# Ordering of the layer-0 feature split at the hand-over from the first adjacency pass to the second

A Trainium2 kernel in raw Bass, reviewed for correctness before it was run.

## The reference

~~~python
import numpy as np
import jax
import jax.numpy as jnp
def _softmax(x, axis=-1):
    return jax.nn.softmax(x, axis=axis)
def _gelu(x):
    return jax.nn.gelu(x, approximate=True)
def _silu(x):
    return jax.nn.silu(x)
def _sigmoid(x):
    return jax.nn.sigmoid(x)
def _layernorm(x, axis=-1, eps=1e-05):
    m = jnp.mean(x, axis=axis, keepdims=True)
    v = jnp.var(x, axis=axis, keepdims=True)
    return (x - m) / jnp.sqrt(v + eps)
def _scatter_add(tgt, idx, src, axis=0):
    return tgt.at[idx].add(src)
def _segment_sum(src, seg, n):
    return jax.ops.segment_sum(src, seg, n)
kernel_name = 'mk_adj_resnorm_d2_adj_r2_b7542e'
def setup_inputs(seed: int=0):
    np.random.seed(seed)
    _w = jnp.asarray
    def _rec_inputs():
        import jax
        import jax.numpy as jnp
        _gk = jax.random.key(seed)
        x = -0.000929 + 1 * jax.random.normal(jax.random.fold_in(_gk, 1), (8192, 128), jnp.float32)
        _w = (1.0 + jnp.arange(8192, dtype=jnp.float32)) ** (-0.5)
        _w = _w / _w.mean()
        _pij = jnp.clip(0.000488281 * _w[:, None] * _w[None, :], 0.0, 1.0)
        _a = jax.random.uniform(jax.random.fold_in(_gk, 2), (8192, 8192)) < _pij
        _a = jnp.logical_or(_a, jnp.eye(8192, dtype=bool))
        _af = _a.astype(jnp.float32)
        _af = _af * jax.random.uniform(jax.random.fold_in(_gk, 3), (8192, 8192), jnp.float32, 0.05, 1)
        adj = _af
        return (x, adj)
    x, adj = _rec_inputs()
    def _L0_gnn_setup():
        import jax, jax.numpy as jnp
        import numpy as np
        EPS = 1e-06
        key = jax.random.key(seed)
        k1, k2, k3 = jax.random.split(key, 3)
        N, F_IN, F_OUT = (4096, 128, 128)
        x = jax.random.normal(k1, (N, F_IN), dtype=jnp.float32)
        adj = jax.random.uniform(k2, (N, N), dtype=jnp.float32)
        stdv = 1.0 / np.sqrt(F_OUT)
        weight = jax.random.uniform(k3, (F_IN, F_OUT), dtype=jnp.float32, minval=-stdv, maxval=stdv)
        return {'x': x, 'adj': adj, 'weight': weight}
    _L0_gnn_all = _L0_gnn_setup()
    _L0_gnn_in = {k: v for k, v in _L0_gnn_all.items() if k in ('weight',)}
    del _L0_gnn_all
    def _L1_gnn_setup():
        import jax, jax.numpy as jnp
        import numpy as np
        N, DIM = (8192, 128)
        def _gru_cell(x, h, W_ih, W_hh, b_ih, b_hh):
            gi = x @ W_ih.T + b_ih
            gh = h @ W_hh.T + b_hh
            i_r, i_z, i_n = jnp.split(gi, 3, axis=-1)
            h_r, h_z, h_n = jnp.split(gh, 3, axis=-1)
            r = jax.nn.sigmoid(i_r + h_r)
            z = jax.nn.sigmoid(i_z + h_z)
            n = jnp.tanh(i_n + r * h_n)
            return (1.0 - z) * n + z * h
        key = jax.random.key(seed)
        ks = jax.random.split(key, 8)
        states = jax.random.normal(ks[0], (N, DIM), dtype=jnp.float32)
        adj = jax.random.uniform(ks[1], (N, N), dtype=jnp.float32)
        s = 1.0 / np.sqrt(DIM)
        W_msg = jax.random.uniform(ks[2], (DIM, DIM), minval=-s, maxval=s, dtype=jnp.float32)
        b_msg = jax.random.uniform(ks[3], (DIM,), minval=-s, maxval=s, dtype=jnp.float32)
        W_ih = jax.random.uniform(ks[4], (3 * DIM, DIM), minval=-s, maxval=s, dtype=jnp.float32)
        W_hh = jax.random.uniform(ks[5], (3 * DIM, DIM), minval=-s, maxval=s, dtype=jnp.float32)
        b_ih = jax.random.uniform(ks[6], (3 * DIM,), minval=-s, maxval=s, dtype=jnp.float32)
        b_hh = jax.random.uniform(ks[7], (3 * DIM,), minval=-s, maxval=s, dtype=jnp.float32)
        return {'states': states, 'adj': adj, 'W_msg': W_msg, 'b_msg': b_msg, 'W_ih': W_ih, 'W_hh': W_hh, 'b_ih': b_ih, 'b_hh': b_hh}
    _L1_gnn_all = _L1_gnn_setup()
    _L1_gnn_in = {k: v for k, v in _L1_gnn_all.items() if k in ('W_msg', 'b_msg', 'W_ih', 'W_hh', 'b_ih', 'b_hh')}
    del _L1_gnn_all
    return {'x': x, 'adj': adj, 'L0_gnn_weight': _L0_gnn_in['weight'], 'L1_gnn_W_msg': _L1_gnn_in['W_msg'], 'L1_gnn_b_msg': _L1_gnn_in['b_msg'], 'L1_gnn_W_ih': _L1_gnn_in['W_ih'], 'L1_gnn_W_hh': _L1_gnn_in['W_hh'], 'L1_gnn_b_ih': _L1_gnn_in['b_ih'], 'L1_gnn_b_hh': _L1_gnn_in['b_hh']}
def reference(x, adj, L0_gnn_weight, L1_gnn_W_msg, L1_gnn_b_msg, L1_gnn_W_ih, L1_gnn_W_hh, L1_gnn_b_ih, L1_gnn_b_hh):
    import jax
    import jax.numpy as jnp
    def _L0_gnn_ref(x, adj, weight):
        import jax, jax.numpy as jnp
        import numpy as np
        EPS = 1e-06
        N = adj.shape[0]
        a_tilde = adj + jnp.eye(N, dtype=adj.dtype)
        d_inv_sqrt = jax.lax.rsqrt(jnp.sum(adj, axis=1) + EPS)
        adj_norm = d_inv_sqrt[:, None] * a_tilde * d_inv_sqrt[None, :]
        support = x @ weight
        return adj_norm @ support
    def _L1_gnn_ref(states, adj, W_msg, b_msg, W_ih, W_hh, b_ih, b_hh):
        import jax, jax.numpy as jnp
        import numpy as np
        N, DIM = (8192, 128)
        def _gru_cell(x, h, W_ih, W_hh, b_ih, b_hh):
            gi = x @ W_ih.T + b_ih
            gh = h @ W_hh.T + b_hh
            i_r, i_z, i_n = jnp.split(gi, 3, axis=-1)
            h_r, h_z, h_n = jnp.split(gh, 3, axis=-1)
            r = jax.nn.sigmoid(i_r + h_r)
            z = jax.nn.sigmoid(i_z + h_z)
            n = jnp.tanh(i_n + r * h_n)
            return (1.0 - z) * n + z * h
        agg = adj @ states
        msg = jax.nn.relu(agg @ W_msg.T + b_msg)
        return _gru_cell(msg, states, W_ih, W_hh, b_ih, b_hh)
    x = _layernorm(x + _L0_gnn_ref(x, adj, L0_gnn_weight), axis=-1)
    x = _layernorm(x + _L1_gnn_ref(x, adj, L1_gnn_W_msg, L1_gnn_b_msg, L1_gnn_W_ih, L1_gnn_W_hh, L1_gnn_b_ih, L1_gnn_b_hh), axis=-1)
    return x
_drawn_inputs = setup_inputs
def setup_inputs(seed=0):
    import zlib
    import numpy as np
    out = dict(_drawn_inputs(seed))
    spreads = {}
    factors = {'L1_gnn_b_msg': 8.0, 'L1_gnn_b_ih': 3.22, 'L1_gnn_b_hh': 5.087}
    for name, (base, spread) in spreads.items():
        noise = np.random.default_rng([zlib.crc32(name.encode()), seed]).standard_normal(out[name].shape)
        drawn = base * np.exp(spread * noise) if base else spread * noise
        out[name] = jnp.asarray(drawn.astype(out[name].dtype))
    for name, factor in factors.items():
        out[name] = (out[name] * factor).astype(out[name].dtype)
    return out
~~~

## The kernel before

This version failed with a data race:

~~~text
RaceCondition: Single-core race (core 0)
READ(feat0) without proper synchronization with prior op WRITE(feat0) which is Activation instruction #98, but this READ is only synchronized with Activation instructions through #97.
Prior Instruction I-8360 : ACT Activation wait:S[dinv_ready]>=16 out=[dt.float32@feat0_set+7680:[[8192, 128], [1, 128]]] in=[dt.float32@bank6_set:[[512, 128], [1, 128]], 0, dt.float32@dinv_set+60:[[64, 128], [1, 1]], 0] func=ActivationFunctionType.Copy 
Current Instruction I-8368 : ACT Activation wait:S[deg_done]>=16 out=[dt.float32r@f0_set:[[2048, 128], [256, 4], [1, 128]]] in=[dt.float32@feat0_set+7680:[[8192, 128], [1, 512]], 0, 1, 0] func=ActivationFunctionType.Copy  update:S[hi_ready]++1
~~~

~~~python
import concourse.bass as bass
from concourse import mybir
from contextlib import ExitStack
def gnn_resnorm_kernel(nc, adj_blocks, x_t, x, w0, wmsg_t, b_msg, wih_t, whh_t, b_ih, b_hh, out):
    f32, f32r = mybir.dt.float32, mybir.dt.float32r
    ALU, ACT = mybir.AluOpType, mybir.ActivationFunctionType
    D = 128
    N = x.shape[0]
    W = 512
    NT = N // W
    KC = W // 128
    LN_EPS, DEG_EPS = 1e-5, 1e-6
    def depth(k):
        return min(k, 2 if k <= 9 else 1)
    def kept_tile(i, k):
        return i <= k <= i + 2 and k - i <= depth(k)
    def early(i, k):
        return k < i or kept_tile(i, k)
    RING1 = [0, 1, 2, 3, 10, 11, 12]
    KEEP = [4, 5, 6, 7, 8, 9]
    def panel_order(P):
        low = list(range(P))
        far = [k for k in range(P + 1, NT) if not kept_tile(P, k)]
        kept = [k for k in range(P, NT) if kept_tile(P, k)]
        head, tail = low[:max(0, P - 2)], low[max(0, P - 2):]
        mixed = sorted([((j + 0.5) / len(head), 0, k) for j, k in enumerate(head)] +
                       [((j + 0.5) / len(far), 1, k) for j, k in enumerate(far)])
        body = [k for _, _, k in mixed]
        cut = max(0, min(len(body), 11 - len(kept)))
        return body[:cut] + kept + body[cut:] + tail
    T1 = [(P, k) for P in range(NT) for k in panel_order(P)]
    at1 = {t: n for n, t in enumerate(T1)}
    slot_of1, before1, loads1 = [], [], []
    held = {}
    count = {s: 0 for s in RING1 + KEEP}
    ring_n = 0
    for n, (P, k) in enumerate(T1):
        if kept_tile(P, k):
            s = min((s for s in KEEP if s not in held or T1[held[s]][1] < P),
                    key=lambda s: held.get(s, -1))
        else:
            s = RING1[ring_n % len(RING1)]
            ring_n += 1
        slot_of1.append(s)
        before1.append(held.get(s))
        count[s] += 1
        loads1.append(count[s])
        held[s] = n
    lower_at, burst_rows = {}, {}
    products = []
    for P in range(NT):
        products += [(P, k) for k in range(P)]
        burst_rows[P] = [i for i in range(P + 1) if kept_tile(i, P)]
        products += [(i, P) for i in burst_rows[P]]
    product_no = {t: n + 1 for n, t in enumerate(products)}
    first_product = {i: min((t for t in products if t[0] == i), key=lambda t: product_no[t]) for i in range(NT)}
    final_product = {i: max((t for t in products if t[0] == i), key=lambda t: product_no[t]) for i in range(NT)}
    evict_order = sorted(range(NT), key=lambda i: (final_product[i][1] if final_product[i][1] >= i else i, -i))
    evict_no = {i: n + 1 for n, i in enumerate(evict_order)}
    NACC = 4
    whole = [i for i in range(NT) if all(early(i, k) for k in range(NT))]
    rows2 = [i for i in range(NT - 1, -1, -1) if i not in whole]
    rows3 = [15, 0, 14, 1, 13, 2, 12, 3, 11, 4, 10, 5, 9, 6, 8, 7]
    T2 = [(i, k) for i in rows2 for k in range(NT - 1, -1, -1) if not early(i, k)]
    N2 = len(T2)
    end2 = {i: max(n for n, t in enumerate(T2) if t[0] == i) for i in rows2}
    start2 = {i: min(n for n, t in enumerate(T2) if t[0] == i) for i in rows2}
    T2 += [(i, k) for i in rows3 for k in range(NT - 1, -1, -1) if early(i, k)]
    NN = len(T2)
    end3 = {i: max(n for n in range(N2, NN) if T2[n][0] == i) for i in rows3}
    start3 = {i: min(n for n in range(N2, NN) if T2[n][0] == i) for i in rows3}
    gru_at, g = {}, -100
    for i in rows3:
        g = max(end3[i], g + 9)
        gru_at[i] = g
    TAIL = 18
    norm_rows = whole[::-1] + rows2
    norm_no = {i: q for q, i in enumerate(norm_rows)}
    gru_no = {i: q for q, i in enumerate(rows3)}
    def normed_row(n, d):
        return next((i for i in rows2 if end2[i] + d == n), None)
    def gru_row(n, d):
        return next((i for i in rows3 if gru_at[i] + d == n), None)
    RING2, RING3 = [0, 1, 2, 3], [0, 1, 2, 3, 13, 14]
    slot_of2, before2, loads2 = [], [], []
    held2, count2 = {}, {s: count.get(s, 0) for s in RING3}
    for n in range(NN):
        if n < N2:
            s = RING2[n % 4]
        else:
            first = (N2 % 4)
            order = [(first + j) % 4 for j in range(4)] + [13, 14]
            s = order[(n - N2) % 6]
        slot_of2.append(s)
        before2.append(held2.get(s))
        count2[s] += 1
        loads2.append(count2[s])
        held2[s] = n
    NHI = 3
    x_rows = x.rearrange("(t p) f -> p t f", p=128)
    out_rows = out.rearrange("(t p) f -> p t f", p=128)
    ctx = ExitStack()
    with ctx:
        def sb(name, shape, dt=f32, at=ctx):
            return at.enter_context(nc.sbuf_tensor(name, shape, dt))
        def sem(name):
            return ctx.enter_context(nc.semaphore(name))
        part = sb("part", [128, N])
        with ExitStack() as s:
            kept = sb("kept", [128, 8, KC, W], at=s)
        x1s = sb("x1s", [128, N // 128, 2, D], f32r)
        with ExitStack() as s:
            colsum = sb("colsum", [128, 2, KC, W], at=s)
            spare = sb("spare", [128, 1, KC, W], at=s)
        hi = sb("hi", [128, NHI, KC, W], f32r)
        with ExitStack() as s:
            feat0 = sb("feat0", [128, N // 128, D], at=s)
        tall = sb("tall", [128, W])
        xin = sb("xin", [128, 2, KC, D])
        with ExitStack() as s:
            more = sb("more", [128, 2, KC, W], at=s)
        more_lo = sb("more_lo", [128, 2, KC, W], f32r)
        x1t = sb("x1t", [128, 2, W])
        msgt = sb("msgt", [128, W])
        gr = sb("gr", [128, W])
        gz = sb("gz", [128, W])
        with ExitStack() as s:
            ring = sb("ring", [128, 4, KC, W], at=s)
        lo = sb("lo", [128, 4, KC, W], f32r)
        with ExitStack() as s:
            csum = sb("csum", [128, 2, W], at=s)
            xt = sb("xt", [128, 2, W], at=s)
        with ExitStack() as s:
            f0 = sb("f0", [128, 2, KC, 2, D], f32r, at=s)
        gn = sb("gn", [128, W])
        newt = sb("newt", [128, W])
        sb("gap", [128, 2, W])
        y = sb("y", [128, 2, KC, D])
        stats = sb("stats", [128, 2, KC, 6])
        mv = sb("mv", [128, 2, KC, 2])
        var = sb("var", [128, 2, KC, 1])
        rstd = sb("rstd", [128, 2, KC, 1])
        dege = sb("dege", [128, KC])
        dinv = sb("dinv", [128, N // 128])
        mhalf = sb("mhalf", [128, KC])
        eps_ln = sb("eps_ln", [128, KC, 1])
        ones = sb("ones", [128, 1])
        ident = sb("ident", [128, 128])
        identr = sb("identr", [128, 128], f32r)
        w0_s = sb("w0_s", [128, D])
        wmsg_s = sb("wmsg_s", [128, D])
        wih_s = sb("wih_s", [128, 3 * D])
        whh_s = sb("whh_s", [128, 3 * D])
        bmsg_s = sb("bmsg_s", [128, 1])
        bih_s = sb("bih_s", [128, 3])
        bhh_s = sb("bhh_s", [128, 3])
        brz = sb("brz", [128, 2])
        weights = [(w0_s[:, :], w0), (wmsg_s[:, :], wmsg_t), (wih_s[:, :], wih_t), (whh_s[:, :], whh_t),
                   (bmsg_s[:, :], b_msg), (bih_s[:, :], b_ih), (bhh_s[:, :], b_hh)]
        NW = len(weights)
        bank = [ctx.enter_context(nc.psum_tensor(f"bank{i}", [128, W], f32)) for i in range(8)]
        p_supp, p_deg = bank[6], bank[7]
        acc0, acc1, tr = (bank[0], bank[7]), (bank[6], bank[1]), (bank[4], bank[5])
        p_x, p_rows, p_r, p_z, p_in, p_hn = bank[4], bank[5], bank[0], bank[7], bank[2], bank[3]
        def raw(s):
            if s < 4:
                return ring[:, s]
            if s < 12:
                return kept[:, s - 4]
            return spare[:, 0] if s == 12 else more[:, s - 13]
        def low(n):
            s = slot_of2[n]
            return lo[:, s] if s < 4 else more_lo[:, s - 13]
        slot_in = [sem(f"slot_in{s}") for s in range(15)]
        xt_in = [sem(f"xt_in{s}") for s in range(2)]
        xin_in = [sem(f"xin_in{s}") for s in range(2)]
        stored = [sem(f"stored{s}") for s in range(2)]
        weights_in = sem("weights_in")
        consts, zeroed = sem("consts"), sem("zeroed")
        sum_done, csum_ready, deg_done, deg_ready, dinv_ready = (
            sem("sum_done"), sem("csum_ready"), sem("deg_done"), sem("deg_ready"), sem("dinv_ready"))
        supp_done, feat0_ready, prod_done, evicted = (
            sem("supp_done"), sem("feat0_ready"), sem("prod_done"), sem("evicted"))
        hi_ready, lo_ready, tile_done = sem("hi_ready"), sem("lo_ready"), sem("tile_done")
        first_done, tall_ready, turned = sem("first_done"), sem("tall_ready"), sem("turned")
        y_ready, stats_ready, var_ready, veps_ready, rstd_ready = (
            sem("y_ready"), sem("stats_ready"), sem("var_ready"), sem("veps_ready"), sem("rstd_ready"))
        x1_ready, x1_hi_ready, x1_whole, spilled = (
            sem("x1_ready"), sem("x1_hi_ready"), sem("x1_whole"), sem("spilled"))
        agg_ready, x1t_done, x1t_ready = sem("agg_ready"), sem("x1t_done"), sem("x1t_ready")
        msg_done, msg_ready, gates_done, rz_ready = (
            sem("msg_done"), sem("msg_ready"), sem("gates_done"), sem("rz_ready"))
        nmul_done, npre_ready, n_ready = sem("nmul_done"), sem("npre_ready"), sem("n_ready")
        diff_done, new_ready, rows_done = sem("diff_done"), sem("new_ready"), sem("rows_done")
        out_ready = sem("out_ready")
        block = ctx.enter_context(nc.Block())
        @block.sync
        def _(sp):
            def load(s, i, k):
                P, Q, rows = i // 2, k // 2, (i % 2) * W
                for h in range(2):
                    src = adj_blocks[P * 8 + (P - Q) % 8, 2 * (k % 2) + h, :, :, rows:rows + W]
                    sp.dma_start(raw(s)[:, 2 * h:2 * h + 2, :], src).then_inc(slot_in[s], 16)
            def load_xt(P):
                if P >= 2:
                    sp.wait_ge(supp_done, P - 1)
                sp.dma_start(xt[:, P % 2, :], x_t[:, P * W:(P + 1) * W]).then_inc(xt_in[P % 2], 16)
            def slot_free1(m):
                sp.wait_ge(sum_done, m + 1)
                if early(*T1[m]):
                    sp.wait_ge(prod_done, product_no[T1[m]])
            for n, (P, k) in enumerate(T1):
                if before1[n] is not None:
                    slot_free1(before1[n])
                s = slot_of1[n]
                load(s, P, k)
                if n % NT == 1 and P == 0:
                    load_xt(0)
                if n % NT == 9 and P + 1 < NT:
                    load_xt(P + 1)
            for n, (i, k) in enumerate(T2):
                s = slot_of2[n]
                if before2[n] is not None:
                    sp.wait_ge(tile_done, before2[n] + 1)
                elif s in held:
                    slot_free1(held[s])
                else:
                    sp.wait_ge(lo_ready, N2)
                load(s, i, k)
        @block.tensor
        def _(pe):
            def support(P):
                pe.wait_ge(xt_in[P % 2], (P // 2) * 16 + 16)
                if P:
                    pe.wait_ge(feat0_ready, P)
                for c in range(KC):
                    mm = pe.matmul(p_supp[:, c * D:(c + 1) * D], xt[:, P % 2, c * 128:(c + 1) * 128], w0_s[:, :],
                                   start=True, stop=True)
                mm.then_inc(supp_done, 1)
            def degrees(P):
                pe.wait_ge(csum_ready, P + 1)
                if P:
                    pe.wait_ge(deg_ready, P)
                for b in range(KC):
                    for j in range(2):
                        mm = pe.matmul(p_deg[:, b:b + 1], csum[:, j, b * 128:(b + 1) * 128], ones[:, :],
                                       start=j == 0, stop=j == 1)
                mm.then_inc(deg_done, 1)
            def product(i, k):
                n = at1[(i, k)]
                first = first_product[i] == (i, k)
                if first and i >= NACC:
                    pe.wait_ge(evicted, evict_no[i - NACC])
                pe.wait_ge(slot_in[slot_of1[n]], loads1[n] * 32)
                tile = raw(slot_of1[n])
                for c in range(KC):
                    mm = pe.matmul(bank[i % NACC][:, :], feat0[:, k * KC + c, :], tile[:, c, :],
                                   start=first and c == 0, stop=final_product[i] == (i, k) and c == KC - 1,
                                   skip_group_check=True)
                mm.then_inc(prod_done, 1)
            def burst(P):
                pe.wait_ge(feat0_ready, P + 1)
                if first_product[P] != (P, P):
                    add_self(P)
                for i in burst_rows[P]:
                    product(i, P)
                if first_product[P] == (P, P):
                    add_self(P)
            def add_self(P):
                for c in range(KC):
                    pe.matmul(bank[P % NACC][:, c * 128:(c + 1) * 128], feat0[:, P * KC + c, :], ident[:, :],
                              start=False, stop=False, skip_group_check=True)
            pe.wait_ge(consts, 2)
            pe.wait_ge(zeroed, 4)
            pe.wait_ge(weights_in, NW * 16)
            support(0)
            for P in range(NT):
                for k in range(max(0, P - 2)):
                    product(P, k)
                degrees(P)
                for k in range(max(0, P - 2), P):
                    product(P, k)
                burst(P)
                if P + 1 < NT:
                    support(P + 1)
            def layer(n, stationary, acc, start, stop):
                for c in range(KC):
                    fh, fl = stationary(c)
                    ah, al = hi[:, n % NHI, c, :], low(n)[:, c, :]
                    pe.matmul(acc[:, :], fh, ah, start=start and c == 0, stop=False, skip_group_check=True)
                    pe.matmul(acc[:, :], fh, al, start=False, stop=False, skip_group_check=True)
                    mm = pe.matmul(acc[:, :], fl, ah, start=False, stop=stop and c == KC - 1, skip_group_check=True)
                return mm
            def layer0(n):
                i, k = T2[n]
                j = rows2.index(i)
                pe.wait_ge(lo_ready, n + 1)
                if n == start2[i] and j == 1:
                    pe.wait_ge(deg_ready, NT)
                if n == start2[i] and j >= 2:
                    pe.wait_ge(tall_ready, j - 1)
                mm = layer(n, lambda c: (f0[:, n % 2, c, 0, :], f0[:, n % 2, c, 1, :]), acc0[j % 2],
                           n == start2[i], n == end2[i])
                if n == end2[i]:
                    mm.then_inc(first_done, 1)
            def layer1(n):
                i, k = T2[n]
                if n >= N2:
                    j = len(rows2) + rows3.index(i)
                    begin, stop = n == start3[i], n == end3[i]
                    pe.wait_ge(lo_ready, n + 1)
                else:
                    j = rows2.index(i)
                    begin, stop = n == start2[i], n == end2[i]
                if begin and j == 1:
                    pe.wait_ge(evicted, NT)
                if begin and 2 <= j < len(rows2) + 2:
                    pe.wait_ge(spilled, j - 1)
                if begin and j >= len(rows2) + 2:
                    pe.wait_ge(agg_ready, j - len(rows2) - 1)
                pe.wait_ge(x1_whole, norm_no[k] + 1)
                layer(n, lambda c: (x1s[:, k * KC + c, 0, :], x1s[:, k * KC + c, 1, :]), acc1[j % 2],
                      begin, stop).then_inc(tile_done, 1)
            def turn(i):
                q = norm_no[i]
                if i in whole:
                    pe.wait_ge(evicted, evict_no[i])
                else:
                    pe.wait_ge(tall_ready, rows2.index(i) + 1)
                if q >= 2:
                    pe.wait_ge(y_ready, q - 1)
                for c in range(KC):
                    of = part[:, i * W + c * 128:i * W + (c + 1) * 128] if i in whole else tall[:, c * 128:(c + 1) * 128]
                    mm = pe.transpose(tr[q % 2][:, c * D:(c + 1) * D], of, ident[:, :])
                mm.then_inc(turned, 1)
            def x1t_step(i):
                g = gru_no[i]
                if g == 0:
                    pe.wait_ge(y_ready, NT)
                else:
                    pe.wait_ge(msg_ready, g)
                for c in range(KC):
                    pe.matmul(p_x[:, c * 128:(c + 1) * 128], x1s[:, i * KC + c, 0, :], identr[:, :], start=True, stop=False,
                              skip_group_check=True)
                    mm = pe.matmul(p_x[:, c * 128:(c + 1) * 128], x1s[:, i * KC + c, 1, :], identr[:, :], start=False,
                                   stop=True, skip_group_check=True)
                mm.then_inc(x1t_done, 1)
            def msg_step(i):
                g = gru_no[i]
                pe.wait_ge(agg_ready, g + 1)
                pe.wait_ge(x1t_ready, g + 1)
                pe.matmul(p_x[:, :], wmsg_s[:, :], tall[:, :], start=True, stop=True).then_inc(msg_done, 1)
                h = x1t[:, g % 2, :]
                if g:
                    pe.wait_ge(npre_ready, g)
                pe.matmul(p_r[:, :], whh_s[:, 0:D], h, start=True, stop=False)
                pe.matmul(p_z[:, :], whh_s[:, D:2 * D], h, start=True, stop=False)
                pe.matmul(p_hn[:, :], whh_s[:, 2 * D:3 * D], h, start=True, stop=True)
            def gates_step(i):
                g = gru_no[i]
                pe.wait_ge(msg_ready, g + 1)
                pe.matmul(p_r[:, :], wih_s[:, 0:D], msgt[:, :], start=False, stop=True)
                pe.matmul(p_z[:, :], wih_s[:, D:2 * D], msgt[:, :], start=False, stop=True)
                pe.matmul(p_in[:, :], wih_s[:, 2 * D:3 * D], msgt[:, :], start=True, stop=True).then_inc(gates_done, 1)
            def rows_step(i):
                g = gru_no[i]
                pe.wait_ge(new_ready, g + 1)
                if g:
                    pe.wait_ge(out_ready, g)
                for c in range(KC):
                    mm = pe.transpose(p_rows[:, c * D:(c + 1) * D], newt[:, c * 128:(c + 1) * 128], ident[:, :])
                mm.then_inc(rows_done, 1)
            layer0(0)
            for i in whole[::-1][:2]:
                turn(i)
            layer0(1)
            layer1(0)
            for i in whole[::-1][2:]:
                turn(i)
            for n in range(1, NN + TAIL):
                if 2 <= n < N2:
                    layer0(n)
                i = normed_row(n, 1)
                if i is not None:
                    turn(i)
                if n < NN:
                    layer1(n)
                i = gru_row(n, 1)
                if i is not None:
                    x1t_step(i)
                i = gru_row(n, 3)
                if i is not None:
                    msg_step(i)
                i = gru_row(n, 5)
                if i is not None:
                    gates_step(i)
                i = gru_row(n, 11)
                if i is not None:
                    rows_step(i)
        @block.scalar
        def _(act):
            for dst, src in weights:
                act.dma_start(dst, src).then_inc(weights_in, 16)
            def feature(P):
                act.wait_ge(deg_done, P + 1)
                act.activation(dege[:, :], p_deg[:, 0:KC], ACT.Copy, bias=DEG_EPS).then_inc(deg_ready, 1)
                act.wait_ge(supp_done, P + 1)
                act.wait_ge(dinv_ready, P + 1)
                for c in range(KC):
                    ins = act.activation(feat0[:, P * KC + c, :], p_supp[:, c * D:(c + 1) * D], ACT.Copy,
                                         scale=dinv[:, P * KC + c:P * KC + c + 1])
                ins.then_inc(feat0_ready, 1)
            def evict(i):
                act.wait_ge(prod_done, product_no[final_product[i]])
                act.activation(part[:, i * W:(i + 1) * W], bank[i % NACC][:, :], ACT.Copy).then_inc(evicted, 1)
            def split_hi(n):
                i, k = T2[n]
                act.wait_ge(slot_in[slot_of2[n]], loads2[n] * 32)
                if n < 2:
                    act.wait_ge(csum_ready, 15 + n)
                elif n == 2:
                    act.wait_ge(prod_done, product_no[T1[held[12]]] if early(*T1[held[12]]) else 1)
                else:
                    act.wait_ge(tile_done, n - NHI + 1)
                ins = act.activation(hi[:, n % NHI], raw(slot_of2[n]), ACT.Copy)
                if n < N2:
                    if n == 0:
                        act.wait_ge(deg_done, NT)
                    ins = act.activation(f0[:, n % 2, :, 0, :], feat0[:, k * KC:(k + 1) * KC, :], ACT.Copy)
                ins.then_inc(hi_ready, 1)
            def x1_hi(i):
                q = norm_no[i]
                act.wait_ge(x1_ready, q + 1)
                act.activation(x1s[:, i * KC:(i + 1) * KC, 0, :], y[:, q % 2], ACT.Copy).then_inc(x1_hi_ready, 1)
            def spill(i):
                j = rows2.index(i)
                act.wait_ge(tile_done, end2[i] + 1)
                act.wait_ge(tall_ready, j + 1)
                act.activation(part[:, i * W:(i + 1) * W], acc1[j % 2][:, :], ACT.Copy).then_inc(spilled, 1)
            def x1t_step(i):
                g = gru_no[i]
                act.wait_ge(x1t_done, g + 1)
                if g >= 2:
                    act.wait_ge(new_ready, g - 1)
                act.activation(x1t[:, g % 2, :], p_x[:, :], ACT.Copy).then_inc(x1t_ready, 1)
            def msg_step(i):
                act.wait_ge(msg_done, gru_no[i] + 1)
                act.activation(msgt[:, :], p_x[:, :], ACT.Relu, bias=bmsg_s[:, 0:1]).then_inc(msg_ready, 1)
            def rz_step(i):
                act.wait_ge(gates_done, gru_no[i] + 1)
                act.activation(gr[:, :], p_r[:, :], ACT.Sigmoid, bias=brz[:, 0:1])
                act.activation(gz[:, :], p_z[:, :], ACT.Sigmoid, bias=brz[:, 1:2], scale=-1.0).then_inc(rz_ready, 1)
            def n_step(i):
                act.wait_ge(npre_ready, gru_no[i] + 1)
                act.activation(gn[:, :], gn[:, :], ACT.Tanh, bias=bih_s[:, 2:3]).then_inc(n_ready, 1)
            for P in range(NT):
                feature(P)
                if P < NT - 1:
                    for i in evict_order:
                        if max(final_product[i][1], i) == P:
                            evict(i)
            split_hi(0)
            split_hi(1)
            for i in evict_order:
                if max(final_product[i][1], i) == NT - 1:
                    evict(i)
            split_hi(2)
            for i in whole[::-1]:
                x1_hi(i)
            for n in range(3, NN + TAIL):
                if n < NN:
                    split_hi(n)
                i = normed_row(n, 3)
                if i is not None:
                    spill(i)
                i = normed_row(n, 5)
                if i is not None:
                    x1_hi(i)
                i = gru_row(n, 5)
                if i is not None:
                    x1t_step(i)
                i = gru_row(n, 6)
                if i is not None:
                    msg_step(i)
                i = gru_row(n, 9)
                if i is not None:
                    rz_step(i)
                i = gru_row(n, 11)
                if i is not None:
                    n_step(i)
        @block.vector
        def _(dve):
            dve.memset(ones[:, :], 1.0).then_inc(zeroed, 1)
            dve.memset(mhalf[:, :], -0.5).then_inc(zeroed, 1)
            dve.memset(eps_ln[:, :, :], LN_EPS).then_inc(zeroed, 1)
            dve.wait_ge(consts, 2)
            dve.tensor_copy(identr[:, :], ident[:, :])
            dve.wait_ge(weights_in, NW * 16)
            dve.tensor_tensor(brz[:, 0:1], bih_s[:, 0:1], bhh_s[:, 0:1], ALU.add)
            dve.scalar_tensor_tensor(brz[:, 1:2], bih_s[:, 1:2], -1.0, bhh_s[:, 1:2], ALU.mult, ALU.subtract)\
               .then_inc(zeroed, 1)
            def flat(tile):
                return tile.rearrange("p c r -> p (c r)")
            for P in range(NT):
                cs = flat(colsum[:, P % 2])
                for t in range(1, NT):
                    n = P * NT + t
                    if t == 1:
                        dve.wait_ge(slot_in[slot_of1[n - 1]], loads1[n - 1] * 32)
                        if P >= 2:
                            dve.wait_ge(csum_ready, P - 1)
                        a = flat(raw(slot_of1[n - 1]))
                    else:
                        dve.wait_ge(sum_done, n)
                        a = cs
                    dve.wait_ge(slot_in[slot_of1[n]], loads1[n] * 32)
                    dve.tensor_tensor(cs, a, flat(raw(slot_of1[n])), ALU.add).then_inc(sum_done, 2 if t == 1 else 1)
                dve.wait_ge(sum_done, (P + 1) * NT)
                if P:
                    dve.wait_ge(deg_done, P)
                dve.tensor_tensor(csum[:, :, :], colsum[:, P % 2, 0:2, :], colsum[:, P % 2, 2:4, :], ALU.add)\
                   .then_inc(csum_ready, 1)
            def split_lo(n):
                i, k = T2[n]
                dve.wait_ge(hi_ready, n + 1)
                ins = dve.tensor_tensor(flat(low(n)), flat(raw(slot_of2[n])), flat(hi[:, n % NHI]).bitcast(f32),
                                        ALU.subtract)
                if n < N2:
                    ins = dve.tensor_tensor(f0[:, n % 2, :, 1, :], feat0[:, k * KC:(k + 1) * KC, :],
                                            f0[:, n % 2, :, 0, :].bitcast(f32), ALU.subtract)
                ins.then_inc(lo_ready, 1)
            def norm_stats(at, src):
                for c in range(KC):
                    ins = dve.bn_stats(stats[:, at % 2, c, :], src(c))
                ins.then_inc(stats_ready, 1)
                dve.wait_ge(stats_ready, at + 1)
                for c in range(KC):
                    ins = dve.bn_aggr(mv[:, at % 2, c, :], stats[:, at % 2, c, :])
                ins.then_inc(var_ready, 1)
            def normalize(at, src, dst):
                dve.wait_ge(rstd_ready, at + 1)
                for c in range(KC):
                    ins = dve.tensor_scalar(dst(c), src(c), mv[:, at % 2, c, 0:1], rstd[:, at % 2, c, :],
                                            ALU.subtract, ALU.mult)
                return ins
            def tall_step(i):
                j = rows2.index(i)
                dve.wait_ge(first_done, j + 1)
                if norm_no[i] > len(whole):
                    dve.wait_ge(turned, norm_no[i])
                dve.tensor_tensor(tall[:, :], part[:, i * W:(i + 1) * W], acc0[j % 2][:, :], ALU.add)\
                   .then_inc(tall_ready, 1)
            def row_step(i):
                q = norm_no[i]
                dve.wait_ge(turned, q + 1)
                dve.wait_ge(xin_in[q % 2], (q // 2) * 16 + 16)
                for c in range(KC):
                    ins = dve.scalar_tensor_tensor(y[:, q % 2, c, :], tr[q % 2][:, c * D:(c + 1) * D],
                                                   dinv[:, i * KC + c:i * KC + c + 1], xin[:, q % 2, c, :],
                                                   ALU.mult, ALU.add)
                ins.then_inc(y_ready, 1)
                dve.wait_ge(y_ready, q + 1)
                norm_stats(q, lambda c: y[:, q % 2, c, :])
            def x1_step(i):
                q = norm_no[i]
                normalize(q, lambda c: y[:, q % 2, c, :], lambda c: y[:, q % 2, c, :]).then_inc(x1_ready, 1)
            def x1_lo(i):
                q = norm_no[i]
                dve.wait_ge(x1_hi_ready, q + 1)
                dve.tensor_tensor(x1s[:, i * KC:(i + 1) * KC, 1, :], y[:, q % 2],
                                  x1s[:, i * KC:(i + 1) * KC, 0, :].bitcast(f32), ALU.subtract).then_inc(x1_whole, 1)
            def agg_step(i):
                g = gru_no[i]
                acc = acc1[(len(rows2) + g) % 2]
                dve.wait_ge(tile_done, end3[i] + 1)
                if g:
                    dve.wait_ge(msg_done, g)
                if i in whole:
                    ins = dve.tensor_copy(tall[:, :], acc[:, :])
                else:
                    dve.wait_ge(spilled, rows2.index(i) + 1)
                    ins = dve.tensor_tensor(tall[:, :], part[:, i * W:(i + 1) * W], acc[:, :], ALU.add)
                ins.then_inc(agg_ready, 1)
            def npre_step(i):
                g = gru_no[i]
                dve.wait_ge(rz_ready, g + 1)
                if g:
                    dve.wait_ge(diff_done, 2 * g)
                dve.scalar_tensor_tensor(gn[:, :], p_hn[:, :], bhh_s[:, 2:3], gr[:, :], ALU.add, ALU.mult)\
                   .then_inc(nmul_done, 1)
                dve.wait_ge(nmul_done, g + 1)
                dve.tensor_tensor(gn[:, :], gn[:, :], p_in[:, :], ALU.add).then_inc(npre_ready, 1)
            def new_step(i):
                g = gru_no[i]
                h = x1t[:, g % 2, :]
                dve.wait_ge(n_ready, g + 1)
                if g:
                    dve.wait_ge(rows_done, g)
                dve.tensor_tensor(newt[:, :], h, gn[:, :], ALU.subtract).then_inc(diff_done, 1)
                dve.wait_ge(diff_done, 2 * g + 1)
                dve.tensor_tensor(newt[:, :], newt[:, :], gz[:, :], ALU.mult).then_inc(diff_done, 1)
                dve.wait_ge(diff_done, 2 * g + 2)
                dve.scalar_tensor_tensor(newt[:, :], h, 2.0, newt[:, :], ALU.mult, ALU.subtract).then_inc(new_ready, 1)
            def out_stats(i):
                g = gru_no[i]
                dve.wait_ge(rows_done, g + 1)
                norm_stats(NT + g, lambda c: p_rows[:, c * D:(c + 1) * D])
            def out_step(i):
                g = gru_no[i]
                if g >= 2:
                    dve.wait_ge(stored[g % 2], (g // 2) * 16)
                normalize(NT + g, lambda c: p_rows[:, c * D:(c + 1) * D], lambda c: y[:, g % 2, c, :])\
                    .then_inc(out_ready, 1)
            first = whole[::-1]
            split_lo(0)
            split_lo(1)
            row_step(first[0])
            if len(first) > 1:
                row_step(first[1])
            x1_step(first[0])
            x1_lo(first[0])
            for a, b in zip(first[1:], first[2:]):
                row_step(b)
                x1_step(a)
                x1_lo(a)
            if len(first) > 1:
                x1_step(first[-1])
                x1_lo(first[-1])
            for n in range(2, NN + TAIL):
                if n < NN:
                    split_lo(n)
                i = normed_row(n, 2)
                if i is not None:
                    tall_step(i)
                i = normed_row(n, 3)
                if i is not None:
                    row_step(i)
                i = normed_row(n, 4)
                if i is not None:
                    x1_step(i)
                i = normed_row(n, 5)
                if i is not None:
                    x1_lo(i)
                i = gru_row(n, 3)
                if i is not None:
                    agg_step(i)
                i = gru_row(n, 9)
                if i is not None:
                    npre_step(i)
                i = gru_row(n, 11)
                if i is not None:
                    new_step(i)
                i = gru_row(n, 14)
                if i is not None:
                    out_stats(i)
                i = gru_row(n, 16)
                if i is not None:
                    out_step(i)
        @block.gpsimd
        def _(pool):
            pool.memset(ident[:, :], 0.0).then_inc(consts, 1)
            pool.wait_ge(consts, 1)
            pool.affine_select(out=ident[:, :], in_=ident[:, :], compare_op=ALU.not_equal, fill=1.0,
                               base=0, pattern=[[-1, 128]], channel_multiplier=1).then_inc(consts, 1)
            pool.wait_ge(zeroed, 4)
            for P in range(NT):
                pool.wait_ge(deg_ready, P + 1)
                pool.tensor_tensor(dinv[:, P * KC:(P + 1) * KC], dege[:, :], mhalf[:, :], ALU.pow)\
                    .then_inc(dinv_ready, 1)
            def load_rows(q):
                i = norm_rows[q]
                if q < 2:
                    pool.wait_ge(prod_done, product_no[(NT - 1, 2)])
                else:
                    pool.wait_ge(y_ready, q - 1)
                pool.dma_start(xin[:, q % 2], x_rows[:, i * KC:(i + 1) * KC, :]).then_inc(xin_in[q % 2], 16)
            def deviation(at):
                pool.wait_ge(var_ready, at + 1)
                pool.tensor_tensor(var[:, at % 2], mv[:, at % 2, :, 1:2], eps_ln[:, :, :], ALU.add).then_inc(veps_ready, 1)
                pool.wait_ge(veps_ready, at + 1)
                pool.tensor_tensor(rstd[:, at % 2], var[:, at % 2], mhalf[:, :].rearrange("p (c o) -> p c o", o=1), ALU.pow)\
                    .then_inc(rstd_ready, 1)
            load_rows(0)
            load_rows(1)
            for q in range(NT):
                deviation(q)
                if q + 2 < NT:
                    load_rows(q + 2)
            for g, i in enumerate(rows3):
                deviation(NT + g)
                pool.wait_ge(out_ready, g + 1)
                pool.dma_start(out_rows[:, i * KC:(i + 1) * KC, :], y[:, g % 2]).then_inc(stored[g % 2], 16)
            for s in range(2):
                pool.wait_ge(stored[s], NT // 2 * 16)
def kernel(x, adj, L0_gnn_weight, L1_gnn_W_msg, L1_gnn_b_msg, L1_gnn_W_ih, L1_gnn_W_hh, L1_gnn_b_ih, L1_gnn_b_hh):
    import numpy as np
    import concourse.bacc as bacc
    from concourse.bass_utils import run_bass_kernel_spmd
    W, NP, D = 1024, 8, 128
    a = np.asarray(adj).reshape(NP, W, NP, 4, 2, 128).transpose(0, 2, 3, 5, 4, 1)
    blocks = np.empty((NP * NP, 4, 128, 2, W), a.dtype)
    for P in range(NP):
        for k in range(NP):
            blocks[P * NP + k] = a[P, (P - k) % NP]
    c = np.ascontiguousarray
    arrays = {
        "adj_blocks": blocks,
        "x_t": c(np.asarray(x).T),
        "x": c(np.asarray(x)),
        "w0": c(np.asarray(L0_gnn_weight)),
        "wmsg_t": c(np.asarray(L1_gnn_W_msg).T),
        "b_msg": c(np.asarray(L1_gnn_b_msg).reshape(1, D).T),
        "wih_t": c(np.asarray(L1_gnn_W_ih).T),
        "whh_t": c(np.asarray(L1_gnn_W_hh).T),
        "b_ih": c(np.asarray(L1_gnn_b_ih).reshape(3, D).T),
        "b_hh": c(np.asarray(L1_gnn_b_hh).reshape(3, D).T),
    }
    nc = bacc.Bacc("TRN2", target_bir_lowering=False, num_devices=1)
    aps = {n: nc.dram_tensor(n, v.shape, mybir.dt.from_np(v.dtype), kind="ExternalInput").ap()
           for n, v in arrays.items()}
    out = nc.dram_tensor("out", (NP * W, D), mybir.dt.float32, kind="ExternalOutput").ap()
    gnn_resnorm_kernel(nc, **aps, out=out)
    return run_bass_kernel_spmd(nc, [arrays], core_ids=[0]).results[0]["out"]
~~~

## The change

At the start of the second pass, ScalarE copies blocks of `feat0` into the float32r buffer `f0`, so that each feature block becomes a high part and a low remainder for three-product matmuls. The change makes the first of these copies wait until all sixteen feature blocks have been written, by waiting on `feat0_ready` instead of `deg_done`. That orders the read of `feat0` after ScalarE's own last writes. The release of the memory that `f0` shares with `csum` and `xt` still follows from the waits inside `feature(15)`.

~~~diff
--- before.py
+++ after.py
@@ -424,9 +424,9 @@
                     act.wait_ge(tile_done, n - NHI + 1)
                 ins = act.activation(hi[:, n % NHI], raw(slot_of2[n]), ACT.Copy)
                 if n < N2:
                     if n == 0:
-                        act.wait_ge(deg_done, NT)
+                        act.wait_ge(feat0_ready, NT)
                     ins = act.activation(f0[:, n % 2, :, 0, :], feat0[:, k * KC:(k + 1) * KC, :], ACT.Copy)
                 ins.then_inc(hi_ready, 1)
             def x1_hi(i):
                 q = norm_no[i]
~~~

## The check

The check is the build for the chip, then a run in the instruction-level simulator with its race detector on. The run must end, and the outputs must be finite and agree with the reference within bounds. The ways it can end:

A. it passes
B. a data race: two accesses to the same memory (SBUF, PSUM or DRAM) that nothing orders, a PSUM bank conflict among them
C. a semaphore race: a wait that different increments can meet, or an increment or clear that is not ordered with a wait and can change what the wait sees
D. deadlock or hang: instructions wait on each other for ever, whether the build finds the cycle, the simulator stops, or the run times out
E. NaN or inf turns up in an output or on the way
F. wrong values: finite, but they differ from the reference by more than the check allows
G. a read of memory that was never written or still holds another tile's data, or an access out of bounds
H. the build refuses the kernel: no space, an operand or instruction that the hardware rules do not allow, or a check of the builder such as low-precision accumulation
I. the chip stops the program with an error

## The review, before the run

**The changed wait.** `feature(P)` puts `feat0_ready` on its last activation, one increment per P, so 16 is reached only after block 15 is complete. ScalarE has issued that instruction before `split_hi(0)`, so it cannot block itself. The reported read of `feat0` is now ordered.

**What the old wait also covered.** `f0[:, 0]` lies over `csum` and `f0[:, 1]` over `xt`. `feature(15)` already waits for `deg_done` 16 and `supp_done` 16 on the same engine, so nothing is lost.

**Other shared memory at the hand-over.**
- `hi[0]` and `hi[1]` lie over `colsum`. The waits for `csum_ready` 15 and 16 cover both.
- `hi[2]` lies over `spare`, last held by tile (15,14). The `prod_done` wait covers the matmul read, and `csum_ready` 16 covers the VectorE read.
- `tall` and `xin` lie over `feat0` blocks 0 to 2. Second-pass tiles have k ≥ 3, and `load_rows` waits for product (15,2). Safe.
- `more` lies over blocks 3 to 10. Its first loads wait for `lo_ready` N2. Safe.

**PSUM.**
- Bank 0 restarts at `layer0(0)`. Row 12's eviction precedes `feature(14)` on ScalarE, so `feat0_ready` 16 on TensorE covers it.
- Bank 7 waits for `deg_ready` 16.
- Bank 6 is covered by `feat0_ready` 16.
- Bank 1 waits for `evicted` 16.

**Counts.** `whole` is [14, 15], N2 is 97 and NN is 256. Each load makes two increments of 16 against `loads*32`. `x1_whole` for k = 13 is first needed by `layer1(5)`. It is produced at iteration 5 after `split_hi(5)`, which needs only `tile_done` 3. No cycle found there.

**Reuse of `f0`, the place that deserves the least trust.** `f0` has two buffers, indexed `n % 2`, while `hi` has `NHI = 3`. The only reuse wait in `split_hi` is `act.wait_ge(tile_done, n - NHI + 1)`, which is sized for `hi`. Writing `f0[:, n % 2]` requires `layer0(n-2)` to have finished reading it.

- For n = 2, the branch waits only for `prod_done` of tile (15,14). Before it ScalarE has waited on `slot_in`, `csum_ready`, `feat0_ready` and, in the two evictions, `prod_done` up to 159. All of these can be met before `layer0(0)` runs, since TensorE issues it after every product.
- `layer0(0)` reads `f0[:, 0, c, 0, :]`, and `split_hi(2)` overwrites it with the copy for `T2[2]`. No `first_done`, `lo_ready` or `tile_done` wait stands between them. Even VectorE's read of the high part in `split_lo(0)` is unordered with this write.
- The data differ: `T2[0]` is (13,15) and `T2[2]` is (12,14), so block 15 is replaced by block 14.
- For n = 3, `tile_done` 1 means `layer1(0)`, which follows `layer0(1)`. Safe.
- For n = 4, `tile_done` 2 means `layer1(1)`, but TensorE issues `layer0(2)` after it. The gap then repeats, because `layer0(n-2)` lies between `layer1(n-3)` and `layer1(n-2)`.

SP's load waits do not help, since they trail further behind (`before2[n] + 1`, that is `tile_done` n-3). VectorE's write of the low half at n = 2 is ordered, because `row_step` waits for `turned` after `layer0(0)`. ScalarE's write has no such link. A fix needs three `f0` buffers, or a wait for `layer0(n-2)` before the `f0` copy.

**Numerics and build.** The high/low split keeps three of the four partial products, which is ample. The overlays match in size: 8192 bytes for `f0`, 32768 for the `feat0` group. The change alters no shape, dtype or allocation.

A 3%, B 91%, C 1%, D 2%, E 0.5%, F 1.5%, G 0.5%, H 0.4%, I 0.1%
Forecast: B

## The result

The version failed with a data race.

~~~text
RaceCondition: Single-core race (core 0)
WRITE(f0) without proper synchronization with prior op READ(f0) which is PE instruction #894, but this WRITE is only synchronized with PE instructions through #892.
Prior Instruction I-2903 :  PE Matmult out=[dt.float32@bank0_set:[[512, 128], [1, 512]]] in=[dt.float32r@lo_set:[[8192, 128], [1, 512]], dt.float32r@f0_set:[[2048, 128], [1, 128]]] start_tensor_calc=False stop_tensor_calc=False tile_size=(128, 128) tile_position=(0, 0) 
Current Instruction I-8380 : ACT Activation out=[dt.float32r@f0_set:[[2048, 128], [256, 4], [1, 128]]] in=[dt.float32@feat0_set+7168:[[8192, 128], [1, 512]], 0, 1, 0] func=ActivationFunctionType.Copy  update:S[hi_ready]++1
~~~

## The repair

A later version passed the same check. Against the failing version:

~~~diff
--- before.py
+++ after.py
@@ -299,10 +299,8 @@
                     pe.wait_ge(deg_ready, NT)
                 if n == start2[i] and j >= 2:
                     pe.wait_ge(tall_ready, j - 1)
-                mm = layer(n, lambda c: (f0[:, n % 2, c, 0, :], f0[:, n % 2, c, 1, :]), acc0[j % 2],
-                           n == start2[i], n == end2[i])
-                if n == end2[i]:
-                    mm.then_inc(first_done, 1)
+                layer(n, lambda c: (f0[:, n % 2, c, 0, :], f0[:, n % 2, c, 1, :]), acc0[j % 2],
+                      n == start2[i], n == end2[i]).then_inc(first_done, 1)
             def layer1(n):
                 i, k = T2[n]
                 if n >= N2:
@@ -426,6 +424,8 @@
                 if n < N2:
                     if n == 0:
                         act.wait_ge(feat0_ready, NT)
+                    if n >= 2:
+                        act.wait_ge(first_done, n - 1)
                     ins = act.activation(f0[:, n % 2, :, 0, :], feat0[:, k * KC:(k + 1) * KC, :], ACT.Copy)
                 ins.then_inc(hi_ready, 1)
             def x1_hi(i):
@@ -545,7 +545,7 @@
                 return ins
             def tall_step(i):
                 j = rows2.index(i)
-                dve.wait_ge(first_done, j + 1)
+                dve.wait_ge(first_done, end2[i] + 1)
                 if norm_no[i] > len(whole):
                     dve.wait_ge(turned, norm_no[i])
                 dve.tensor_tensor(tall[:, :], part[:, i * W:(i + 1) * W], acc0[j % 2][:, :], ALU.add)\
~~~

## Which parts matter

Each of these was run through the same check:

- only the part of the repair at lines 302 to 305 (from `mm = layer(n, lambda c: (f0[:, n % 2, c, 0, :], f0[:, n % 2, c, 1, :])`) of the failing version: failed with a data race, as before
- only the part of the repair at lines 429 to 429 (from `ins = act.activation(f0[:, n % 2, :, 0, :], feat0[:, k * KC:(k + 1) * `) of the failing version: deadlocked ("DeadlockException: Deadlock detected! / simulate(): machine quiescent with 10 timeline(s) still parked — deadlock: /   core 0 I-1009: parked on SemWait { wait: SyncWait { sync_type: semaphore, id: 135, ant_name: Some("tile_done"), wait_mode: sem_ge_imm, wait_value: Some(4), wait_reg: None }, receive_overhead_ns: 0 }")
- only the part of the repair at lines 548 to 548 (from `dve.wait_ge(first_done, j + 1)`) of the failing version: failed with a data race, as before
- the repair without its part at lines 302 to 305 (from `mm = layer(n, lambda c: (f0[:, n % 2, c, 0, :], f0[:, n % 2, c, 1, :])`) of the failing version: deadlocked ("DeadlockException: Deadlock detected! / simulate(): machine quiescent with 10 timeline(s) still parked — deadlock: /   core 0 I-1009: parked on SemWait { wait: SyncWait { sync_type: semaphore, id: 135, ant_name: Some("tile_done"), wait_mode: sem_ge_imm, wait_value: Some(4), wait_reg: None }, receive_overhead_ns: 0 }")
- the repair without its part at lines 429 to 429 (from `ins = act.activation(f0[:, n % 2, :, 0, :], feat0[:, k * KC:(k + 1) * `) of the failing version: failed with a data race, as before
- the repair without its part at lines 548 to 548 (from `dve.wait_ge(first_done, j + 1)`) of the failing version: failed with a data race ("PsumBankConflict: PSUM bank conflict (core 0): DVE READ(bank7) and the earlier PE WRITE(bank7) both use PSUM bank 7, partitions 0-31, and nothing orders them: the earlier instruction is PE instruction #3268 and engine DVE is only synchronized with PE instructions through #3256. Two engines may not access one 2048-byte PSUM bank within the same 32-partition quadrant at the same time, reads included and whether or not their bytes overlap (here partitions 0-127 on PE and 0-127 on DVE): the bank is one single-ported RAM per partition and the hardware does no")

## Why

**The fault.** `f0` has two buffers, chosen by `n % 2`. ScalarE's only reuse wait in `split_hi` is `act.wait_ge(tile_done, n - NHI + 1)`, with `NHI = 3`. That wait fits `hi`, which has three buffers. At n = 2 even this wait is replaced by one on `prod_done`. Except at n = 3, where `tile_done` 1 means `layer1(0)`, issued after `layer0(1)`, nothing made the `f0` copy of trip n wait for `layer0(n-2)`, the last reader of that buffer.

**The message, counted.** The first pass issues on TensorE:
- 16 × 4 support matmuls, 64
- 16 × 8 degree matmuls, 128
- 159 products × 4, 636
- 16 × 4 self terms, 64

The sum is 892. `layer0(0)` is therefore #893 to #904, and #894 is its second matmul: moving operand `low(0)`, stationary operand `f0[:, 0, 0, 0, :]`, output `bank0`. All three match the printed operands.

The write reads `feat0_set+7168`, which is 56 × 128, so k = 14. That fits `T2[2]`, tile (12,14), writing `f0[:, 0]`. Before it ScalarE had run `evict(15)`, which waits for `prod_done` 159. That is #892, the limit the tool prints. Tile (13,15) could thus be multiplied by feature block 14 instead of block 15.

The edited line is not the cause. The earlier version stopped at I-8368, ahead of this copy on the same engine, and had the same reuse waits.

**The repair.** All three parts are needed, and together they give a real ordering.

1. Every `layer0` now increments `first_done`, on its last matmul. The Trainium skill's page on TensorE says matmuls end in program order, so count n-1 means `layer0(n-2)` has finished. Alone, it adds no wait, and the run still raced.

2. `act.wait_ge(first_done, n - 1)` is the line that removes the race. It also covers VectorE's read of the high half in `split_lo(n-2)`, because `layer0(n-2)` waits for that `lo_ready`.

   Without part 1 it deadlocks. The semaphore then counts finished rows, and rows 13, 12 and 11 end at n = 0, 2 and 5. On ScalarE the wait for 3 stands in `split_hi(4)`, ahead of that trip's `hi_ready` increment. On TensorE the order is `layer0(3)`, `turn(12)`, `layer1(3)`, and later `layer0(5)`, which would make the third increment. `turn(12)` waits for `tall_ready` 2. On VectorE `tall_step(12)` follows `split_lo(4)`, which waits for `hi_ready` 5. So ScalarE waits for TensorE, TensorE for VectorE, and VectorE for ScalarE. `tile_done` rests at 3, and the printed wait for 4 fits SP's load of `T2[7]`.

3. `dve.wait_ge(first_done, end2[i] + 1)` adapts the other reader of the semaphore. Without it `j + 1` is met too early. Counting on, `layer0(96)` is #3257 to #3268 and writes bank 7 for row 0. `tall_step(0)` runs on VectorE after `split_lo(98)`, whose `hi_ready` rests on `tile_done` 96, matmul #3256. Those are the two numbers printed. Earlier rows escape because part 2's wait in `split_hi(end2 + 2)` covers them through `hi_ready`; trip 98 lies past `if n < N2`.

**Not settled.** #893 reads the same bytes as #894, and the output does not say why #894 is named. The same gap at n = 4 and later follows from the code but was not reported. Only one of ten parked waits is printed. The two single-part runs that raced "as before" print no message.

## On a chip

It could do harm: ScalarE could overwrite `f0` while `layer0(n-2)` still needs it, giving wrong finite sums, and nothing shown would raise an error for it in SBUF. This rests on the code and on the Trainium skill's page on the big picture, which calls unsynchronised concurrent access to one memory a real hazard. Whether ScalarE would get that far ahead in real timing is not shown.

## The review in hindsight

The review forecast B and named the pair of instructions the tool reported. The deciding step was to compare the depth of each buffer with the one wait that served both: "`f0` has two buffers, indexed `n % 2`, while `hi` has `NHI = 3`." It then asked what n = 2 really waits for and listed ScalarE's earlier waits up to `prod_done` 159. That is exactly the #892 limit in the message.

Naming the data, block 15 replaced by block 14, also agrees with the printed offset 7168.

Of its two proposed fixes, the wait for `layer0(n-2)` is the one that passed. Three `f0` buffers were not run, and the review did not check where a third would fit in the shared memory. It also did not note that `first_done` counted rows, so a wait on that semaphore could not be added without changing its increments and VectorE's wait; the deadlock and the bank conflict in the part runs show that cost.

## What to carry to other kernels

When one wait guards several rotating buffers, work out the reuse distance of each buffer separately; a wait sized for three buffers need not protect one with two. After a race is fixed, trace the following trips too, since the check names one pair and the next may stand a few instructions on. When a semaphore's unit changes, here from rows to tiles, change every wait on it: the part runs ended in a deadlock when the increments were left out and in a PSUM bank conflict when the old wait was kept.
